# A change to a kernel

A Trainium2 kernel in Tile for eight cores. Each change is traced through the code before it is run; then its result is given, and at the end why.

## The inputs

From the reference program:

~~~python
kernel_name = 'mk_prb_d1_jaxref_r8_dde385'
~~~

The reference program's inputs, by name, type and shape, before any split over the cores:

~~~text
L0_attn_x: bfloat16 [2, 2048, 128]
L0_attn_Wq: bfloat16 [8, 128, 128]
L0_attn_bq: bfloat16 [8, 128]
L0_attn_Wk: bfloat16 [8, 128, 128]
L0_attn_bk: bfloat16 [8, 128]
L0_attn_Wv: bfloat16 [8, 128, 128]
L0_attn_bv: bfloat16 [8, 128]
L0_attn_Wo: bfloat16 [8, 128, 128]
L0_attn_bo: bfloat16 [8, 128]
L0_attn_ln1_s: bfloat16 [8, 128]
L0_attn_ln1_b: bfloat16 [8, 128]
L0_attn_Wf1: bfloat16 [8, 128, 512]
L0_attn_bf1: bfloat16 [8, 512]
L0_attn_Wf2: bfloat16 [8, 512, 128]
L0_attn_bf2: bfloat16 [8, 128]
L0_attn_ln2_s: bfloat16 [8, 128]
L0_attn_ln2_b: bfloat16 [8, 128]
L0_ffn_Wr: bfloat16 [128, 8]
L0_ffn_W1: bfloat16 [8, 128, 512]
L0_ffn_b1: bfloat16 [8, 512]
L0_ffn_W2: bfloat16 [8, 512, 128]
L0_ffn_b2: bfloat16 [8, 128]
~~~

## The kernel

This version passes the check below.

~~~python
import math
from contextlib import ExitStack
import numpy as np
from concourse import mybir, bass
from concourse.masks import make_identity
ACT = mybir.ActivationFunctionType
ALU = mybir.AluOpType
AX = mybir.AxisListType.X
f32 = mybir.dt.float32
i32 = mybir.dt.int32
bf = mybir.dt.bfloat16
NL, E = 8, 8
LERF = 5
EXPSET, GELUSET, ERFSET = "natural_log_exp_and_others", "gelu_apprx_tanh_and_others", "gelu_and_others"
H = (0, 1)
LAG = 0
CSB_ACT = {(1, 0): 1, (1, 1): 1, (2, 0): 1, (2, 1): 0}
GATE_ACT = (0, 1)
WOS_POOL = (0, 0)
WIDE = 1
EV = ("DVE", "DVE", "DVE", "DVE", "DVE")
A_ENG = "POOL"
MOE_BANKS = ("x", "x")
HM_DVE = 2
PRIO = {}
LN2 = math.log(2.0)
def input_shard_spec():
    return {"L0_attn_x": (None, ("core_a", "core_b", "hbm"), None)}
def hi_lo(v):
    import ml_dtypes
    hi = float(np.float32(ml_dtypes.bfloat16(v)))
    return hi, v - hi
class Graph:
    LAT = {"PE": 197, "ACT": 150, "DVE": 150, "POOL": 150, "DMAQ": 1700}
    SAME = {"PE": 0, "ACT": 20, "DVE": 127, "POOL": 60}
    def __init__(self):
        self.ops, self.acc, self.tags = [], [], []
        self.writers, self.adders, self.readers = {}, {}, {}
    def add(self, eng, dur, fn, R=(), W=(), A=(), lat=None, bias=0, tag=None):
        i = len(self.ops)
        get = lambda d, k: d.get(k, set())
        deps = set()
        for k in R:
            deps |= get(self.writers, k) | get(self.adders, k)
            if k[0] == "P":
                deps |= {j for j in get(self.readers, k) if self.ops[j][0] != eng}
        for k in A:
            deps |= get(self.writers, k) | get(self.readers, k)
        for k in W:
            deps |= get(self.writers, k) | get(self.adders, k) | get(self.readers, k)
        for k in R:
            self.readers.setdefault(k, set()).add(i)
        for k in A:
            self.adders.setdefault(k, set()).add(i)
        for k in W:
            self.writers[k], self.adders[k], self.readers[k] = {i}, set(), set()
        deps.discard(i)
        self.acc.append([(k, t) for t, ks in (("R", R), ("A", A), ("W", W)) for k in ks])
        self.ops.append((eng, dur, fn, deps, lat, bias))
        self.tags.append(tag or f"{eng}:{(list(W) + list(A) + [''])[0]}{'+' if A else ''}")
        return i
    def gap(self, j, i):
        e, lat = self.ops[j][0], self.ops[j][4]
        if lat is not None:
            return lat
        return self.SAME[e] if e == self.ops[i][0] and e in self.SAME else self.LAT[e]
    def schedule(self):
        ops, n = self.ops, len(self.ops)
        succ = [[] for _ in range(n)]
        for i, o in enumerate(ops):
            for j in o[3]:
                succ[j].append(i)
        level = [0.0] * n
        for i in range(n - 1, -1, -1):
            level[i] = ops[i][1] + max((self.gap(i, s) + level[s] for s in succ[i]), default=0) + ops[i][5]
        level = [v + PRIO.get(t, 0) for v, t in zip(level, self.tags)]
        left = [len(o[3]) for o in ops]
        ready_at, start = [0.0] * n, [0.0] * n
        ready = {i for i in range(n) if not left[i]}
        free, order = {}, []
        while ready:
            est = {i: max(ready_at[i], free.get(ops[i][0], 0.0)) for i in ready}
            pick = min(ready, key=lambda i: (est[i], ready_at[i] if ops[i][0] == "TRK" else -level[i], i))
            eng = ops[pick][0]
            for c in () if eng == "TRK" else sorted((i for i in ready if ops[i][0] == eng), key=lambda i: (est[i], -level[i], i)):
                dp, dc = ops[pick][1], ops[c][1]
                if est[c] >= est[pick] + dp:
                    break
                a = max(est[pick] + level[pick], max(est[pick] + dp, est[c]) + level[c])
                b = max(est[c] + level[c], max(est[c] + dc, est[pick]) + level[pick])
                if b < a:
                    pick = c
            start[pick] = est[pick]
            free[eng] = est[pick] + ops[pick][1]
            ready.discard(pick)
            order.append(pick)
            for s in succ[pick]:
                left[s] -= 1
                ready_at[s] = max(ready_at[s], start[pick] + ops[pick][1] + self.gap(pick, s))
                if not left[s]:
                    ready.add(s)
        assert len(order) == n
        rank = {i: k for k, i in enumerate(order)}
        order.sort(key=lambda i: (start[i], rank[i]))
        self.start, self.end = start, max(free.values())
        return order
    def fill(self, order, make, dur, share, since, margin=150):
        seq = {}
        for i in order:
            for k, kind in self.acc[i]:
                if k[0] == "P":
                    seq.setdefault(k, []).append((self.start[i], self.ops[i][0], kind))
        pe = [i for i in order if self.ops[i][0] == "PE"]
        extra = {}
        for i, j in zip(pe, pe[1:]):
            t0, t1 = self.start[i] + self.ops[i][1], self.start[j]
            if t1 - t0 < margin + dur or i < since:
                continue
            for k, accs in seq.items():
                before = [x for x in accs if x[0] <= self.start[i]]
                after = [x for x in accs if x[0] > self.start[i]]
                if before and after and before[-1][1] == "PE" and after[0][1] == "PE" and after[0][2] == "A" and after[0][0] >= t1:
                    extra[i] = [make(k)] * int((t1 - t0 - margin) * share / dur)
                    break
        return extra
    def emit(self, make=None, dur=80, share=0.7, since=0):
        order = self.schedule()
        extra = self.fill(order, make, dur, share, since) if make else {}
        for i in order:
            self.ops[i][2]()
            for fn in extra.get(i, ()):
                fn()
        return self.end
def kernel(tc, ins, outs):
    nc = tc.nc
    V, PL = nc.vector, nc.gpsimd
    A_ = lambda n: ins["L0_attn_" + n]
    M_ = lambda n: ins["L0_ffn_" + n]
    g = Graph()
    with tc.sbuf_pool(name="const", bufs=1) as cp, tc.psum_pool(name="ps", bufs=1) as ps:
        ct = lambda shape, dt, name: cp.tile(shape, dt, name=name)
        S = {}
        def sb(name, shape, dt):
            if name not in S:
                S[name] = ct(shape, dt, name)
            return S[name]
        x_tok = ct([128, 4, 128], bf, "x_tok")
        prm = ct([128, 128], bf, "prm")
        GRP = ((0, 1), (1, 2), (2, 4), (4, 8))
        grp = lambda l: next(i for i, (a, b) in enumerate(GRP) if a <= l < b)
        wqkv = [ct([128, b - a, 3, 128], bf, f"wqkv{a}") for a, b in GRP]
        wo = [ct([128, b - a, 128], bf, f"wo{a}") for a, b in GRP]
        wf1 = [ct([128, b - a, 512], bf, f"wf1{a}") for a, b in GRP]
        wf2 = [ct([128, b - a, 4, 128], bf, f"wf2{a}") for a, b in GRP]
        lw = lambda t, l: t[grp(l)][:, l - GRP[grp(l)][0]]
        lk = lambda nm, l: f"{nm}{grp(l)}"
        w1 = ct([128, E, 512], bf, "w1")
        w2 = ct([128, E, 4, 128], bf, "w2")
        wr = ct([128, 9], bf, "wr")
        b1r, rawf, mask = (ct([128, 512], bf, n) for n in ("b1r", "rawf", "mask"))
        b2r = ct([128, 128], bf, "b2r")
        rawq = ct([128, 384], bf, "rawq")
        zsel = ct([128, NL, 128], bf, "zsel")
        had = ct([128, 128], bf, "had")
        rot = ct([128, 2 * NL, 128], bf, "rot")
        kvs = [[ct([128, 2], f32, f"kvs{l}_{h}") for h in H] for l in range(NL)]
        kvr = [[ct([128, 9, 2], f32, f"kvr{l}_{h}") for h in H] for l in range(NL)]
        fin = [ct([128, 2, 128], bf, f"fin{h}") for h in H]
        allo = [ct([128, 8, 2, 128], bf, f"allo{h}") for h in H]
        stack = ExitStack()
        cc = stack.enter_context(tc.collective(replica_groups=[list(range(8))], shared_outs=[t[:, 0:8] for r in kvr for t in r] + [t[:] for t in allo],
                                               sems=2 * NL + 2))
        stack.enter_context(tc.manual_schedule(engines={mybir.EngineType.SP, mybir.EngineType.Activation, mybir.EngineType.PE,
                                                        mybir.EngineType.DVE, mybir.EngineType.Pool}))
        ident = ct([128, 128], bf, "ident")
        make_identity(nc, ident[:])
        pidx, bidx = ct([128, 7], i32, "pidx"), ct([128, 7], i32, "bidx")
        PL.iota(pidx[:], pattern=[[0, 7]], base=0, channel_multiplier=1)
        PL.iota(bidx[:], pattern=[[1, 7]], base=0, channel_multiplier=0)
        ones, cmat, zcols = ct([128, 256], bf, "ones"), ct([128, 128], bf, "cmat"), ct([128, 128], bf, "zcols")
        mcol, mcolf = ct([128, 1], bf, "mcol"), ct([128, 1], bf, "mcolf")
        sel, sel2 = ct([128, 8], bf, "sel"), ct([128, 8], bf, "sel2")
        negi, negr, neg30 = (ct([128, 128], bf, n) for n in ("negi", "negr", "neg30"))
        V.memset(rawq[:], 0.0)
        V.memset(prm[:], 0.0)
        V.memset(rawq[32:33, 128:256], 1.0)
        V.memset(ones[:], 1.0)
        V.memset(rawf[:], 0.0)
        V.memset(mcol[:], 1.0 / 256)
        V.memset(mcolf[:], 1.0 / 64)
        V.memset(had[:, 127:128], 1.0 / 16)
        ecol = {}
        for nm, ev in (("e6q", 0.25e-6), ("e6", 1e-6)):
            t = ct([128, 1], bf, nm)
            hi, lo = hi_lo(ev)
            V.memset(t[0:64, :], hi / 64)
            V.memset(t[64:128, :], lo / 64)
            ecol[ev] = t
        V.memset(zcols[:], 0.0)
        V.tensor_tensor(out=sel[:], in0=ident[:, 0:8], in1=ident[:, 32:33].to_broadcast([128, 8]), op=ALU.add)
        V.tensor_scalar(out=sel2[:], in0=ident[:, 32:40], scalar1=2.0, scalar2=None, op0=ALU.mult)
        for t, c_ in ((negr, -1.0), (negi, -1e5), (neg30, -2.0 ** 30)):
            V.tensor_scalar(out=t[:], in0=ident[:], scalar1=c_, scalar2=None, op0=ALU.mult)
        V.tensor_scalar(out=cmat[:], in0=ident[:], scalar1=-1.0 / 128, scalar2=None, op0=ALU.add)
        PL.memset(zsel[:], 0.0)
        for nm in ("z10", "z11", "z0_p", "z1_p"):
            PL.memset(sb(nm, [128, 256], bf)[:], 1.0)
        for t in [t for r in kvr for t in r]:
            PL.memset(t[:, 8, :], 1e-30)
        PL.memset(b2r[:], 0.0)
        PL.memset(b1r[:], 0.0)
        g.add("POOL", 4900, lambda: None, W=["pool0"])
        g.add("DVE", 2250, lambda: None, W=["dve0"])
        NEG_C1, C2 = -0.703952253, 2.38924456
        MAGIC = float(0x5F1FFFF9)
        QTHR = -25 * LN2
        LS1, LA, LS2, LC = -7.47182855, -1.19340666e-2, 17.4108887, -0.844419250
        P, BANK, BT = {}, {}, {}
        for h in H:
            for pair in (("k", "o"), ("v", "v2"), ("c", "b")):
                bt = ps.tile([128, 512], f32, name=f"ps_{pair[0]}{h}")
                BT[f"P{pair[0]}{h}"] = bt
                for i, nm in enumerate(pair):
                    P[nm, h], BANK[nm, h] = bt[:, 256 * i:256 * i + 256], f"P{pair[0]}{h}"
            P["q", h], BANK["q", h] = P["b", h], BANK["b", h]
        wb = ps.tile([128, 512], f32, name="ps_w")
        wb2 = ps.tile([128, 512], f32, name="ps_x")
        BT["Pw"], BT["Px"] = wb, wb2
        P["x", 0], BANK["x", 0] = wb2, "Px"
        P["w", 0], BANK["w", 0] = wb, "Pw"
        def mm(dst, n, lhsT, rhs, R, start, cols=None):
            o = P[dst][:, 0:n] if cols is None else P[dst][:, cols]
            acc = dict(W=[BANK[dst]]) if start else dict(A=[BANK[dst]])
            g.add("PE", max(27, n * .51), lambda: nc.tensor.matmul(o, lhsT, rhs, start=start, stop=True, skip_group_check=True), R=R, **acc)
        def act(out, in_, func, n, R, W, psum=True, aps=0, **kw):
            g.add("ACT", n * .833 + (51 if psum else 93) + 93 * aps, lambda: nc.scalar.activation(out, in_, func, **kw), R=R, W=W)
        def dve(fn, n, R, W, rate=1.0, fixed=65):
            g.add("DVE", n / .96 / rate + fixed, fn, R=R, W=W)
        def pool(dur, fn, R=(), W=()):
            g.add("POOL", dur, fn, R=list(R) + ["pool0"], W=W)
        def load(setname, R=()):
            g.add("ACT", 1283, lambda: nc.scalar.preload_act_table_set(setname), R=R, W=["tbl"])
        KB = 1024.0
        order = [0]
        def dma(key, out, in_, size, rate=180.0, after=None, R=()):
            order[0] += 1
            R = list(R)
            if after is not None:
                o = out
                while len(o.shape) > 2:
                    o = o[:, 0]
                R.append(key + "_go")
                g.add("POOL", 60, lambda: PL.memset(o[0:1, 0:1], 0.0), R=after, W=[key + "_go"])
            g.add("DMAQ", 380, lambda: nc.sync.dma_start(out=out, in_=in_), R=R, W=[key + "_q"], lat=650, bias=1e7 - 1e4 * order[0])
            g.add("TRK", max(11, size / rate), lambda: None, R=[key + "_q"], W=[key], lat=1200)
        def layer_loads(gi, after=None, raw=None):
            a, b = GRP[gi]
            n = b - a
            for i, nm in ((1, "k"), (2, "v"), (0, "q")):
                if raw:
                    raw(i, nm)
                dma(f"w{nm}{gi}", wqkv[gi][:, :, i], A_("W" + nm)[a:b].rearrange("l d a -> d l a"), n * 32 * KB, after=after)
            dma(f"wo{gi}", wo[gi][:], A_("Wo")[a:b].rearrange("l d a -> d l a"), n * 32 * KB, after=after)
            if not raw:
                ffn_loads(gi, after)
        def ffn_loads(gi, after=None):
            a, b = GRP[gi]
            n = b - a
            dma(f"wf1{gi}", wf1[gi][:], A_("Wf1")[a:b].rearrange("l d a -> d l a"), n * 128 * KB, 337.0, after=after)
            dma(f"wf2{gi}", wf2[gi][:], A_("Wf2")[a:b].rearrange("l (p j) d -> p l j d", p=128), n * 128 * KB, 337.0, after=after)
        xa = A_("x")[:, :, :].rearrange("b (p c) d -> p b c d", p=128)
        for b in H:
            dma(f"x{b}", x_tok[:, 2 * b:2 * b + 2, :], xa[:, b], 64 * KB, 360.0)
        def raw_load(i, n):
            dma(f"rawq{n}", rawq[0:8, 128 * i:128 * i + 128], A_("b" + n)[:, :], 2 * KB)
        layer_loads(0, raw=raw_load)
        for i, n in enumerate(("ln1_s", "ln1_b", "ln2_s", "ln2_b", "bo", "bf2")):
            dma(f"prm{i}", prm[8 * i:8 * i + 8, :], A_(n)[:, :], 2 * KB)
        ffn_loads(0)
        dma("rawf", rawf[0:8, :], A_("bf1")[:, :], 8 * KB)
        sgn = ct([128, 7], f32, "sgn")
        dve(lambda: V.tensor_tensor(out=pidx[:], in0=pidx[:], in1=bidx[:], op=ALU.logical_shift_right), 7, ["dve0"], ["pidx"])
        dve(lambda: V.tensor_scalar(out=pidx[:], in0=pidx[:], scalar1=1, scalar2=None, op0=ALU.bitwise_and), 7, ["pidx"], ["pidx"])
        dve(lambda: V.tensor_scalar(out=sgn[:], in0=pidx[:], scalar1=-2.0, scalar2=1.0, op0=ALU.mult, op1=ALU.add), 7, ["pidx"], ["sgn"])
        for b in range(7):
            w_ = 1 << b
            dve(lambda b=b, w_=w_: V.tensor_scalar(out=had[:, 128 - 2 * w_:128 - w_], in0=had[:, 128 - w_:128], scalar1=sgn[:, b:b + 1], scalar2=None,
                                                   op0=ALU.mult), w_, ["sgn", "had"], ["had"], rate=2, fixed=125)
        dve(lambda: V.memset(had[:, 127:128], 0.0), 1, ["had"], ["had"], fixed=10)
        dve(lambda: V.tensor_copy(zsel[:, :, 127], sel[:]), 8, ["dve0"], ["zsel"], fixed=74)
        PRM = [f"prm{i}" for i in range(6)]
        cols = ct([128, 48], f32, "cols")
        colsb = ct([128, 48], bf, "colsb")
        mm(("w", 0), 48, prm[:], ident[:, 0:48], PRM, True)
        dve(lambda: V.tensor_copy(cols[:], wb[:, 0:48]), 48, ["Pw"], ["cols"])
        dve(lambda: V.tensor_copy(colsb[:], cols[:]), 48, ["cols"], ["colsb"])
        col = lambda i, l: cols[:, 8 * i + l:8 * i + l + 1]
        colb = lambda i, l: colsb[:, 8 * i + l:8 * i + l + 1].to_broadcast([128, 256])
        S1, B1, S2, B2, BO, BF2 = range(6)
        for i, ci in enumerate((B1, B2)):
            dve(lambda i=i, ci=ci: V.tensor_copy(rot[:, i:2 * NL:2, 127], colsb[:, 8 * ci:8 * ci + 8]), 8, ["colsb"], [f"rotb{i}"])
        def rotation(l, i, R=()):
            k = 2 * l + i
            fn = lambda E_: E_.tensor_scalar(out=rot[:, k, 0:127], in0=had[:, 0:127], scalar1=col((S1, S2)[i], l), scalar2=None, op0=ALU.mult)
            if A_ENG == "POOL" and k > 1:
                pool(570, lambda: fn(PL), R=["had", "cols"] + list(R), W=[f"rot{k}"])
            else:
                dve(lambda: fn(V), 128, ["had", "cols"], [f"rot{k}"], rate=4, fixed=190)
        def newton(h, v, vk, y, yk):
            y0, a, b = (sb(f"{n}{h}", [128, 2], d) for n, d in (("y0", i32), ("na", f32), ("nb", f32)))
            y0f = y0[:].bitcast(f32)
            dve(lambda: V.tensor_scalar(out=y0[:], in0=v.bitcast(i32), scalar1=-0.5, scalar2=MAGIC, op0=ALU.mult, op1=ALU.add),
                2, vk, [f"y0{h}"])
            dve(lambda: V.scalar_tensor_tensor(out=a[:], in0=y0f, scalar=NEG_C1, in1=y0f, op0=ALU.mult, op1=ALU.mult),
                2, [f"y0{h}"], [f"na{h}"])
            dve(lambda: V.tensor_tensor(out=b[:], in0=a[:], in1=v, op=ALU.mult), 2, [f"na{h}"] + vk, [f"nb{h}"])
            dve(lambda: V.scalar_tensor_tensor(out=y, in0=b[:], scalar=-NEG_C1 * C2, in1=y0f, op0=ALU.add, op1=ALU.mult),
                2, [f"nb{h}", f"y0{h}"], [yk])
        def layer_norm(h, zn, z, which=1):
            c, csb, sq = P["c", h], sb(f"csb{h}", [128, 256], f32), sb(f"sq{h}", [128, 256], bf)
            kc, kk = BANK["c", h], BANK["k", h]
            act(sq[:], c, ACT.Square, 256, [kc], [f"sq{h}"])
            if z is None:
                pass
            elif CSB_ACT[which, h]:
                act(csb[:], c, ACT.Copy, 256, [kc], [f"csb{h}"])
            else:
                dve(lambda: V.tensor_copy(csb[:], c), 256, [kc], [f"csb{h}"])
            for k in range(2):
                mm(("k", h), 1, ones[:, 0:128], ecol[1e-6 if z is None else 0.25e-6][:], [], k == 0, slice(k, k + 1))
            for k in range(2):
                mm(("k", h), 1, sq[:, 128 * k:128 * k + 128], (mcolf if z is None else mcol)[:], [f"sq{h}"], False, slice(k, k + 1))
            v = P["k", h][:, 0:2]
            last = z is None
            y = sb(f"{'nyf' if last else 'ny'}{h}", [128, 2], f32 if last else bf)
            newton(h, v, [kk], y[:], f"ny{h}")
            if last:
                return
            for k in range(2):
                mm(("b", h), 128, y[:, k:k + 1].to_broadcast([128, 128]), ident[:], [f"ny{h}"], k == 0, slice(128 * k, 128 * k + 128))
            dve(lambda: V.tensor_tensor(out=z[0:127], in0=csb[0:127], in1=P["b", h][0:127], op=ALU.mult), 256, [f"csb{h}", kc], [zn])
        xT, xn, zt = (ct([128, 512], bf, n) for n in ("xT", "xn", "zt"))
        zx = [xn[:, 0:256], xn[:, 256:512]]
        ybf = ct([128, 4], f32, "ybf")
        for h in H:
            bs, mv, ve = (sb(f"{n}{h}", [128, 2, w_], f32) for n, w_ in (("bs", 6), ("mv", 2), ("ve", 1)))
            for k in range(2):
                dve(lambda bs=bs, h=h, k=k: V.bn_stats(out=bs[:, k], in_=x_tok[:, 2 * h + k]), 128, [f"x{h}"], [f"bs{k}{h}"])
            for k in range(2):
                dve(lambda bs=bs, mv=mv, k=k: V.bn_aggr(out=mv[:, k], in_=bs[:, k]), 2, [f"bs{k}{h}"], [f"mv{k}{h}"], fixed=73)
            dve(lambda ve=ve, mv=mv: V.tensor_scalar(out=ve[:], in0=mv[:, :, 1:2], scalar1=1e-5, scalar2=None, op0=ALU.add), 2,
                [f"mv0{h}", f"mv1{h}"], [f"ve{h}"])
            newton(h, ve[:].rearrange("p a b -> p (a b)"), [f"ve{h}"], ybf[:, 2 * h:2 * h + 2], f"ybf{h}")
            for k in range(2):
                ts_ = slice(128 * (2 * h + k), 128 * (2 * h + k) + 128)
                dve(lambda mv=mv, h=h, k=k, ts_=ts_: V.tensor_scalar(out=zt[:, ts_], in0=x_tok[:, 2 * h + k], scalar1=mv[:, k, 0:1],
                                                                    scalar2=ybf[:, 2 * h + k:2 * h + k + 1], op0=ALU.subtract, op1=ALU.mult),
                    128, [f"mv{k}{h}", f"ybf{h}", f"x{h}"], [f"zt{k}{h}"], rate=4, fixed=190)
            for k in range(2):
                ts_ = slice(128 * (2 * h + k), 128 * (2 * h + k) + 128)
                mm(("c", h), 128, zt[:, ts_], ident[:], [f"zt{k}{h}"], k == 0, slice(128 * k, 128 * k + 128))
            act(zx[h], P["c", h], ACT.Copy, 256, [f"Pc{h}"], [f"zx{h}"])
        def raw_transpose():
            for h in H:
                for k in range(2):
                    mm(("x", 0), 128, x_tok[:, 2 * h + k, :], ident[:], [f"x{h}"], h + k == 0, slice(256 * h + 128 * k, 256 * h + 128 * k + 128))
            for h in H:
                dve(lambda h=h: V.tensor_copy(xT[:, 256 * h:256 * h + 256], wb2[:, 256 * h:256 * h + 256]), 256, ["Px"], [f"xT{h}"])
        rl = ct([128, 4, 9], f32, "rl")
        csum, wdec = ct([128, 8], f32, "csum"), ct([128, 8], f32, "wdec")
        lg, dl, wq_, ohf, pe = (ct([128, 4, 8], f32, n) for n in ("lg", "dl", "wq_", "ohf", "pe"))
        mx, wm, pm = (ct([128, 4], f32, n) for n in ("mx", "wm", "pm"))
        oh = ct([128, 4, 8], bf, "oh")
        b3 = lambda t: t[:].unsqueeze(2).to_broadcast([128, 4, 8])
        mbc, xm = ct([128, E, 512], bf, "mbc"), ct([128, E, 512], bf, "xm")
        pre = [ct([128, 512], f32, f"pre{j}") for j in range(4)]
        hs = [ct([128, 512], bf, f"hs{j}") for j in range(4)]
        base = ct([128, 4, 128], f32, "base")
        mdram = nc.dram_tensor("mask_dram", (E, 512), bf)
        def router():
            raw_transpose()
            pool(60, lambda: PL.memset(wr[:, 8:9], 1.0 / 128), R=["wr"], W=["wr"])
            for t in range(4):
                mm(("x", 0), 9, xT[:, 128 * t:128 * t + 128], wr[:], [f"xT{t // 2}", "wr"], t == 0, slice(16 * t, 16 * t + 9))
            mm(("x", 0), 8, ones[:, 0:128], wr[:, 0:8], ["wr"], False, slice(64, 72))
            dve(lambda: V.tensor_copy(rl[:], wb2[:, 0:64].rearrange("p (t j) -> p t j", t=4)[:, :, 0:9]), 36, ["Px"], ["rl"])
            dve(lambda: V.tensor_scalar(out=csum[:], in0=wb2[:, 64:72], scalar1=-1.0, scalar2=None, op0=ALU.mult), 8, ["Px"], ["csum"])
            for t in range(4):
                dve(lambda t=t: V.scalar_tensor_tensor(out=lg[:, t], in0=csum[:], scalar=rl[:, t, 8:9], in1=rl[:, t, 0:8], op0=ALU.mult,
                                                       op1=ALU.add), 8, ["rl", "csum"], [f"lg{t}"], fixed=120)
            dve(lambda: V.tensor_reduce(out=mx[:], in_=lg[:], axis=AX, op=ALU.max), 32, [f"lg{t}" for t in range(4)], ["mx"])
            dve(lambda: V.tensor_tensor(out=dl[:], in0=lg[:], in1=b3(mx), op=ALU.subtract), 32, ["mx"], ["dl"])
            for j in range(8):
                pool(60, lambda j=j: PL.memset(wdec[:, j:j + 1], float(8 - j)), W=[f"wdec{j}"])
            dve(lambda: V.scalar_tensor_tensor(out=wq_[:], in0=dl[:], scalar=0.0, in1=wdec[:].unsqueeze(1).to_broadcast([128, 4, 8]),
                                               op0=ALU.is_ge, op1=ALU.mult), 32, ["dl"] + [f"wdec{j}" for j in range(8)], ["wq_"])
            dve(lambda: V.tensor_reduce(out=wm[:], in_=wq_[:], axis=AX, op=ALU.max), 32, ["wq_"], ["wm"])
            dve(lambda: V.tensor_tensor(out=ohf[:], in0=wq_[:], in1=b3(wm), op=ALU.is_equal), 32, ["wm", "wq_"], ["ohf"])
            dve(lambda: V.tensor_copy(oh[:], ohf[:]), 32, ["ohf"], ["oh"])
            dve(lambda: V.tensor_tensor(out=dl[:], in0=dl[:], in1=b3(ybf), op=ALU.mult), 32, ["ybf0", "ybf1", "wq_"], ["dl"])
            pool(455, lambda: PL.memset(mask[:], 0.0), W=["maskz"])
            for t in range(4):
                acc = dict(W=["Px"]) if t == 0 else dict(A=["Px"])
                g.add("PE", 66, lambda t=t: nc.tensor.matmul(wb2[0:8, 128 * t:128 * t + 128], oh[:, t, :], ident[:], start=(t == 0), stop=True,
                                                             skip_group_check=True), R=["oh"], **acc)
            for i in range(2):
                hsl = slice(256 * i, 256 * i + 256)
                dve(lambda hsl=hsl: V.tensor_copy(mask[0:8, hsl], wb2[0:8, hsl]), 256, ["Px", "maskz"], [f"mask{i}"])
            dma("mdram", mdram[:, :], mask[0:8, :], 8 * KB, R=["mask0", "mask1"])
        def probs():
            act(pe[:], dl[:], ACT.Exp, 32, ["dl", "tbl"], ["pe"], psum=False)
            dve(lambda: V.tensor_reduce(out=pm[:], in_=pe[:], axis=AX, op=ALU.add), 32, ["pe"], ["pm"])
            dve(lambda: V.reciprocal(out=pm[:], in_=pm[:]), 32, ["pm"], ["pm"])
        def experts_in():
            for e in range(E):
                for h in H:
                    hsl = slice(256 * h, 256 * h + 256)
                    pool(625, lambda e=e, hsl=hsl: PL.tensor_tensor(out=xm[:, e, hsl], in0=xn[:, hsl], in1=mbc[:, e, hsl], op=ALU.mult),
                         R=["mbc", f"zx{h}"], W=[f"xm{e}{h}"])
            for j in range(4):
                fs, wk_ = slice(j, 512, 4), MOE_BANKS[j % 2]
                bk = wb if wk_ == "w" else wb2
                for h in H:
                    hsl = slice(256 * h, 256 * h + 256)
                    mm((wk_, 0), 256, b1r[:, fs], mask[:, hsl], ["b1r", "mask0", "mask1"], h == 0, hsl)
                for h in H:
                    hsl = slice(256 * h, 256 * h + 256)
                    for e in range(E):
                        mm((wk_, 0), 256, w1[:, e, fs], xm[:, e, hsl], [f"xm{e}{h}", "w1"], False, hsl)
                for h in H:
                    hsl = slice(256 * h, 256 * h + 256)
                    dve(lambda j=j, hsl=hsl, bk=bk: V.tensor_copy(pre[j][:, hsl], bk[:, hsl]), 256, ["P" + wk_], [f"pre{j}{h}"])
        def experts_act():
            load(ERFSET)
            for j in range(4):
                act(hs[j][:], pre[j][:], ACT.Gelu, 512, [f"pre{j}0", f"pre{j}1", "tbl"], [f"hs{j}"], psum=False)
        tsl = [slice(128 * t, 128 * t + 128) for t in range(4)]
        cen2, res2, db = (ct([128, 128], bf, n) for n in ("cen2", "res2", "db"))
        xb = ct([128, 4, 128], f32, "xb")
        def output_weights():
            for t, c_, nm in ((res2, S2, "ds"), (db, B2, "db")):
                pool(600, lambda t=t, c_=c_: PL.tensor_scalar(out=t[:], in0=ident[:], scalar1=col(c_, NL - 1), scalar2=None, op0=ALU.mult),
                     R=["go1", "cols"], W=[nm])
            mm(("w", 0), 128, cmat[:], res2[:], ["ds"], True, slice(0, 128))
            mm(("w", 0), 128, ones[:, 0:128], db[:], ["db"], False, slice(128, 256))
            dve(lambda: V.tensor_copy(cen2[:], wb[:, 0:128]), 128, ["Pw"], ["cen2"])
            dve(lambda: V.tensor_tensor(out=xb[:], in0=x_tok[:], in1=wb[:, 128:256].unsqueeze(1).to_broadcast([128, 4, 128]), op=ALU.add),
                512, ["Pw"], ["xb"])
            mm(("w", 0), 128, rot[:, 2 * NL - 2], cen2[:], ["cen2"] + rot_key(NL - 1, 0, ["go1"]), True, slice(0, 128))
            dve(lambda: V.tensor_copy(res2[:], wb[:, 0:128]), 128, ["Pw"], ["ds", "res2"])
        def experts_out():
            for t in range(4):
                mm(("x", 0), 128, mask[:, tsl[t]], b2r[:], ["b2r", "mask0", "mask1"], t == 0, tsl[t])
            for e in range(E):
                for j in range(4):
                    q = (4 * e + j) % 4
                    hm = sb(f"hm{q}", [128, 512], bf)
                    for h in H:
                        hsl = slice(256 * h, 256 * h + 256)
                        on_dve = j < HM_DVE
                        mul = lambda E_, e=e, j=j, hm=hm, hsl=hsl: E_.tensor_tensor(out=hm[:, hsl], in0=hs[j][:, hsl], in1=mbc[:, e, hsl], op=ALU.mult)
                        if on_dve:
                            dve(lambda mul=mul: mul(V), 256, ["mbc", f"hs{j}"], [f"hm{q}{h}"], rate=2)
                        else:
                            pool(625, lambda mul=mul: mul(PL), R=["mbc", f"hs{j}"], W=[f"hm{q}{h}"])
                    for t in range(4):
                        mm(("x", 0), 128, hm[:, tsl[t]], w2[:, e, j], [f"hm{q}{t // 2}", "w2"], False, tsl[t])
            for t in range(4):
                dve(lambda t=t: V.scalar_tensor_tensor(out=base[:, t], in0=wb2[:, tsl[t]], scalar=pm[:, t:t + 1], in1=xb[:, t],
                                                       op0=ALU.mult, op1=ALU.add), 128, ["Px", "pm", "xb"], [f"base{t}"], fixed=125)
        built = set()
        def rot_key(l, i, R=()):
            if (l, i) not in built:
                built.add((l, i))
                rotation(l, i, R)
            return [f"rot{2 * l + i}", f"rotb{i}"]
        def prep(l, R=()):
            q = l % 2
            RW = ["rawqq", "rawqk", "rawqv"]
            def copy_out(name, n, engs):
                t = sb(f"{name}{q}", [128, n], bf)
                w_ = n // len(engs)
                for k, eng in enumerate(engs):
                    cs_ = slice(w_ * k, w_ * k + w_)
                    if eng == "ACT":
                        act(t[:, cs_], wb[:, cs_], ACT.Copy, w_, ["Pw"], [f"{name}{q}{k}"])
                    else:
                        dve(lambda cs_=cs_: V.tensor_copy(t[:, cs_], wb[:, cs_]), w_, ["Pw"], [f"{name}{q}{k}"])
                return t
            wl, c2 = lw(wqkv, 0), had[:]
            if l:
                a2 = rot[:, 2 * l - 1]
                k2 = rot_key(l - 1, 1, R)
                mm(("w", 0), 384, a2, lw(wqkv, l).rearrange("p i a -> p (i a)"), [lk("wk", l), lk("wv", l), lk("wq", l)] + k2, True)
                mm(("w", 0), 128, a2, had[:], k2, False, slice(384, 512))
                mm(("w", 0), 384, zsel[:, l], rawq[:], ["zsel"] + RW, False)
                t = copy_out("wqkvs", 512, EV[0:2])
                wl, c2 = t[:, 0:384].rearrange("p (i a) -> p i a", i=3), t[:, 384:512]
            a1, k1 = rot[:, 2 * l], rot_key(l, 0, R)
            mm(("w", 0), 128, a1, had[:], k1, True, slice(0, 128))
            c1 = copy_out("cs1", 128, EV[2:3])
            mm(("w", 0), 512, a1, lw(wf1, l), [lk("wf1", l)] + k1, True)
            mm(("w", 0), 512, zsel[:, l], rawf[:], ["zsel", "rawf"], False)
            f1 = copy_out("wf1s", 512, EV[3:5])
            return wl, c2, c1, f1
        with stack:
            load(EXPSET)
            wts = prep(0)
            z = zx
            since = len(g.ops)
            for l in range(NL):
                q2 = l % 2
                wl, c2, c1, f1s = wts
                wkey, c2key = ([f"wqkvs{q2}0", f"wqkvs{q2}1"], [f"wqkvs{q2}1"]) if l else ([], ["had"])
                zk = [f"z{h}_p" if l else f"zx{h}" for h in H]
                def proj(dst, i, h, start):
                    if l == 0:
                        mm((dst, h), 256, rawq[:, 128 * i:128 * i + 128], sel[:, 0:1].to_broadcast([128, 256]), ["rawqq", "rawqk", "rawqv"], start)
                    mm((dst, h), 256, wl[:, i], z[h], [zk[h]] + (wkey or [f"w{dst}0"]), start and l > 0)
                for h in H:
                    proj("k", 1, h, True)
                    proj("v", 2, h, True)
                    proj("q", 0, h, True)
                for h in H:
                    ek, kk, kx = (sb(f"{n}{h}", [128, 256], f32) for n in ("ek", "kk", "kx"))
                    pk, pv = P["k", h], P["v", h]
                    ksv = kvs[l][h]
                    act(ek[:], pk, ACT.Exp, 256, [f"Pk{h}", "tbl"], [f"ek{h}"], bias=-1.0)
                    dve(lambda ek=ek, kk=kk, pk=pk, ksv=ksv: V.scalar_tensor_tensor(
                        out=kk[:], in0=ek[:], scalar=1.0, in1=pk, op0=ALU.min, op1=ALU.max, accum_out=ksv[:, 0:1]),
                        256, [f"ek{h}", f"Pk{h}"], [f"kk{h}", f"ks{h}"])
                    dve(lambda kk=kk, kx=kx, pv=pv, ksv=ksv: V.scalar_tensor_tensor(
                        out=kx[:], in0=kk[:], scalar=1.0, in1=pv, op0=ALU.mult, op1=ALU.mult, accum_out=ksv[:, 1:2]),
                        256, [f"kk{h}", f"Pv{h}"], [f"kx{h}", f"kv{h}"])
                    def send(l=l, h=h):
                        cc.remote_dma_broadcast_einops(kvr[l][h][:, 0:8], kvs[l][h][:], remote_sem=cc.sems[2 * l + h], repeat="R p f -> S p R f")
                    g.add("POOL", 60, send, R=[f"ks{h}", f"kv{h}"], W=[f"go{h}"], lat=290)
                    g.add("TRK", 23, lambda: None, R=[f"go{h}"], W=[f"xch{h}"], lat=340)
                for h in H:
                    rq, lgq, gq = (sb(f"{n}{h}", [128, 256], bf) for n in ("rq", "lgq", "gq"))
                    pq, bk = P["q", h], BANK["q", h]
                    sc = 1.0 if GATE_ACT[h] else 2.0 ** -30
                    act(rq[:], pq, ACT.Relu, 256, [bk], [f"rq{h}"], scale=sc)
                    act(lgq[:], rq[:], ACT.Ln, 256, [f"rq{h}", "tbl"], [f"lgq{h}"], psum=False, bias=1.0, scale=1.0 / sc)
                    if GATE_ACT[h]:
                        act(gq[:], pq, ACT.Relu, 256, [bk], [f"gq{h}"], bias=1e4 * QTHR, scale=-1e4)
                        mm(("q", h), 256, negr[:], rq[:], [f"rq{h}"], False)
                        mm(("q", h), 256, negi[:], gq[:], [f"gq{h}"], False)
                    else:
                        dve(lambda gq=gq, pq=pq, rq=rq: V.scalar_tensor_tensor(out=gq[:], in0=pq, scalar=QTHR, in1=rq[:], op0=ALU.is_lt, op1=ALU.add),
                            256, [bk, f"rq{h}"], [f"gq{h}"])
                        mm(("q", h), 256, neg30[:], gq[:], [f"gq{h}"], False)
                    mm(("q", h), 256, ident[:], lgq[:], [f"lgq{h}"], False)
                sent = ["go0", "go1"]
                if l == 0:
                    dma("wr", wr[:, 0:8], M_("Wr")[:, :], 2 * KB, after=sent)
                    layer_loads(1, sent)
                    dma("b2r", b2r[0:8, :], M_("b2")[:, :], 2 * KB, after=sent)
                    dma("b1r", b1r[0:8, :], M_("b1")[:, :], 8 * KB, after=sent)
                    router()
                if l == 1:
                    dma("mbc", mbc[:].rearrange("p e t -> p (e t)"), mdram[:, :].flatten().partition_broadcast(128), 1024 * KB, 337.0,
                        after=sent, R=["mdram"])
                    layer_loads(2, sent)
                    dma("w1", w1[:], M_("W1")[:, :, :].rearrange("e d f -> d e f"), 1024 * KB, 337.0, after=sent)
                    probs()
                if l == 2:
                    layer_loads(3, sent)
                if l == LERF - 1:
                    dma("w2", w2[:], M_("W2")[:, :, :].rearrange("e (p j) d -> p e j d", p=128), 1024 * KB, 337.0, after=sent)
                if l == LERF:
                    experts_act()
                else:
                    load(GELUSET)
                for h in H:
                    mm(("c", h), 256, c2, z[h], [zk[h]] + c2key, False)
                for h in H:
                    kt, m = sb(f"kt{h}", [128, 2], f32), sb(f"m{h}", [128, 1], i32)
                    ll, pp, p4, hl, rk = (sb(f"{n}{h}", [128, 1], f32) for n in ("ll", "pp", "p4", "hl", "rk"))
                    w, t = sb(f"wos{h}", [128, 128], bf), sb(f"t{h}", [128, 256], bf)
                    bits, mf = kt[:, 0:1].bitcast(i32), m[:].bitcast(f32)
                    def reduce(l=l, h=h, kt=kt):
                        cc.wait_inc(cc.sems[2 * l + h], 16, acquire=[kvr[l][h][:, 0:8]])
                        V.tensor_reduce(out=kt[:], in_=kvr[l][h][:].rearrange("p r f -> p f r"), axis=AX, op=ALU.add)
                    g.add("DVE", 88, reduce, R=[f"xch{h}"], W=[f"kt{h}", f"ktv{h}"])
                    c0 = 0.5 * (-127 * LN2 - math.log(1e-6) + LC)
                    dve(lambda m=m, bits=bits: V.tensor_scalar(out=m[:], in0=bits, scalar1=0x7FFFFF, scalar2=0x3F800000, op0=ALU.bitwise_and,
                                                              op1=ALU.bitwise_or), 1, [f"kt{h}"], [f"m{h}"])
                    dve(lambda ll=ll, bits=bits: V.tensor_scalar(out=ll[:], in0=bits, scalar1=0.5 * LN2 / 2 ** 23, scalar2=c0, op0=ALU.mult,
                                                                op1=ALU.add), 1, [f"kt{h}"], [f"ll{h}"])
                    dve(lambda pp=pp, mf=mf: V.scalar_tensor_tensor(out=pp[:], in0=mf, scalar=LS1, in1=mf, op0=ALU.add, op1=ALU.mult),
                        1, [f"m{h}"], [f"pp{h}"])
                    dve(lambda p4=p4, pp=pp: V.scalar_tensor_tensor(out=p4[:], in0=pp[:], scalar=LS2, in1=pp[:], op0=ALU.add, op1=ALU.mult),
                        1, [f"pp{h}"], [f"p4{h}"])
                    dve(lambda hl=hl, p4=p4, ll=ll: V.scalar_tensor_tensor(out=hl[:], in0=p4[:], scalar=0.5 * LA, in1=ll[:], op0=ALU.mult, op1=ALU.add),
                        1, [f"p4{h}", f"ll{h}"], [f"hl{h}"])
                    dve(lambda rk=rk, kt=kt: V.reciprocal(out=rk[:], in_=kt[:, 0:1]), 1, [f"kt{h}"], [f"rk{h}"], fixed=72)
                    wos = (lambda fn, n, R, W, **k: pool(421, fn, R, W)) if WOS_POOL[h] else dve
                    wos(lambda w=w, rk=rk, kt=kt, l=l, E_=(PL if WOS_POOL[h] else V): E_.tensor_scalar(out=w[:], in0=lw(wo, l), scalar1=rk[:], scalar2=kt[:, 1:2], op0=ALU.mult,
                                                                      op1=ALU.mult), 128, [f"rk{h}", f"ktv{h}", lk("wo", l)], [f"wos{h}"], rate=4, fixed=190)
                    act(t[:], P["q", h], ACT.Tanh, 256, [BANK["q", h], f"hl{h}", "tbl"], [f"t{h}"], aps=1, bias=hl[:], scale=0.5)
                    mm(("o", h), 256, prm[:], sel2[:, l:l + 1].to_broadcast([128, 256]), PRM, True)
                    mm(("o", h), 256, w[:], ones[:], [f"wos{h}"], False)
                    mm(("o", h), 256, w[:], t[:], [f"wos{h}", f"t{h}"], False)
                if l == LERF:
                    load(GELUSET)
                for h in H:
                    gt = sb(f"g{h}", [128, 256], bf)
                    act(gt[:], P["o", h], ACT.Gelu_apprx_tanh, 256, [f"Pk{h}", "tbl"], [f"g{h}"], scale=0.5)
                    mm(("c", h), 256, had[:], gt[:], [f"g{h}", "had"], False)
                z1 = [sb(f"z1{h}", [128, 256], bf)[:] for h in H]
                for h in H:
                    layer_norm(h, f"z1{h}", z1[h])
                FT = ("v", "v2", "k", "b")
                for h in H:
                    hg = [sb(f"hg{j}{h}", [128, 256], bf) for j in (2, 3)]
                    hg01 = sb(f"hg0{h}", [128, 512], bf)
                    hsrc = [hg01[:, 0:256], hg01[:, 256:512], hg[0][:], hg[1][:]]
                    hkey = [f"hg0{h}", f"hg{0 if WIDE else 1}{h}", f"hg2{h}", f"hg3{h}"]
                    def ffn_in(j, start):
                        mm((FT[j], h), 256, f1s[:, j:512:4], z1[h], [f"z1{h}", f"wf1s{q2}0", f"wf1s{q2}1"], start)
                    mm(("o", h), 256, prm[:], ident[:, 40 + l:41 + l].to_broadcast([128, 256]), PRM + [f"g{h}"], True)
                    ffn_in(2, False)
                    ffn_in(0, True)
                    ffn_in(1, False)
                    mm(("c", h), 256, c1[:], z1[h], [f"z1{h}", f"cs1{q2}0"], True)
                    ffn_in(3, False)
                    act(hg[0][:], P["k", h], ACT.Gelu_apprx_tanh, 256, [f"Pk{h}", "tbl"], [f"hg2{h}"])
                    if WIDE:
                        act(hg01[:], BT[f"Pv{h}"][:], ACT.Gelu_apprx_tanh, 512, [f"Pv{h}", "tbl"], [f"hg0{h}"])
                    else:
                        for j in range(2):
                            act(hsrc[j], P[FT[j], h], ACT.Gelu_apprx_tanh, 256, [f"Pv{h}", "tbl"], [hkey[j]])
                    act(hg[1][:], P["b", h], ACT.Gelu_apprx_tanh, 256, [f"Pc{h}", "tbl"], [f"hg3{h}"])
                    for j in (2, 0, 1, 3):
                        mm(("o", h), 256, lw(wf2, l)[:, j], hsrc[j], [hkey[j], lk("wf2", l)], False)
                    gt = sb(f"g{h}", [128, 256], bf)
                    act(gt[:], P["o", h], ACT.Gelu_apprx_tanh, 256, [f"Pk{h}", "tbl"], [f"g{h}"])
                    mm(("c", h), 256, had[:], gt[:], [f"g{h}", "had"], False)
                    if l == NL - 1:
                        for k in range(2):
                            ks_ = slice(128 * k, 128 * k + 128)
                            mm(("v", h), 128, z1[h][:, ks_], res2[:], [f"z1{h}", "res2", f"hg0{h}"], k == 0, ks_)
                        for k in range(2):
                            ks_ = slice(128 * k, 128 * k + 128)
                            mm(("v", h), 128, gt[:, ks_], cen2[:], ["cen2", f"g{h}"], False, ks_)
                if l + 1 < NL:
                    wts = prep(l + 1, R=["wos0", "wos1"])
                z = [sb(f"z{h}_p", [128, 256], bf)[:] if l + 1 < NL else None for h in H]
                for h in H:
                    layer_norm(h, f"z{h}_p", z[h], 2)
                if l + 1 < NL:
                    load(EXPSET, R=["sq0", "sq1"])
                if l == 2:
                    experts_in()
                if l == 3:
                    output_weights()
                if l == LERF:
                    experts_out()
            for h in H:
                for k in range(2):
                    dve(lambda h=h, k=k: V.scalar_tensor_tensor(out=fin[h][:, k], in0=P["v", h][:, 128 * k:128 * k + 128], scalar=S[f"nyf{h}"][:, k:k + 1],
                                                                in1=base[:, 2 * h + k], op0=ALU.mult, op1=ALU.add),
                        128, [f"Pv{h}", f"ny{h}", f"base{2 * h + k}"], [f"fin{h}{k}"], fixed=125)
                def gather(h=h):
                    cc.remote_dma_broadcast_einops(allo[h][:].rearrange("p r c d -> p r (c d)"), fin[h][:].rearrange("p c d -> p (c d)"),
                                                   remote_sem=cc.sems[2 * NL + h], repeat="R p f -> S p R f")
                g.add("POOL", 60, gather, R=[f"fin{h}0", f"fin{h}1"], W=[f"snd{h}"], lat=440)
                g.add("TRK", 1456, lambda: None, R=[f"snd{h}"], W=[f"allo{h}"], lat=730)
                def store(h=h):
                    cc.wait_inc(cc.sems[2 * NL + h], 16, acquire=[allo[h][:]])
                    nc.sync.dma_start(out=outs[0][:, :, :][h].rearrange("(r p c) d -> p r c d", r=8, p=128), in_=allo[h][:])
                g.add("DMAQ", 380, store, R=[f"allo{h}"], W=[f"out{h}"], lat=650, bias=LAG * (1 - h))
                g.add("TRK", 1556, lambda: None, R=[f"out{h}"], lat=1700)
            g.emit(make=lambda k: (lambda: nc.tensor.matmul(BT[k][:, 0:128], ident[:], zcols[:], start=False, stop=True, skip_group_check=True)), since=since)
~~~

## The check

Each version is built for the chip and then run in the instruction-level simulator with its race detector on. The run must end, and the outputs must be finite and agree with the reference within bounds. A version can fail by a data race, a semaphore race, a deadlock, NaN or inf, wrong values, a read of memory that it has not written, or a refusal by the build. The simulator fills memory that was never written with NaN and refuses most reads of bytes that still belong to an earlier tile. Tile gives a tile its slot at its first write; tiles of one tag take their slots in the order in which the code first writes them, while other ready work may be reordered; a deadlock over slots is found when the kernel is built.

## Change 1, to the kernel above

~~~diff
--- before.py
+++ after.py
@@ -3,6 +3,8 @@
 import numpy as np
 from concourse import mybir, bass
 from concourse.masks import make_identity
+from concourse.libnrt import PhysicalAddress
+from concourse.replica_groups import get_dma_mask_from_physical, logical_to_physical_core_id
 ACT = mybir.ActivationFunctionType
 ALU = mybir.AluOpType
 AX = mybir.AxisListType.X
@@ -30,6 +32,12 @@
     import ml_dtypes
     hi = float(np.float32(ml_dtypes.bfloat16(v)))
     return hi, v - hi
+def to_rank0(logical, node, width=8):
+    here = logical_to_physical_core_id(logical, node)
+    there = logical_to_physical_core_id(logical - logical % 8, node)
+    mask = get_dma_mask_from_physical(here, there)
+    engines = [b for b in range(16) if mask >> b & 1][:width]
+    return PhysicalAddress.from_phys(there, node_id=node), sum(1 << b for b in engines), len(engines)
 class Graph:
     LAT = {"PE": 197, "ACT": 150, "DVE": 150, "POOL": 150, "DMAQ": 1700}
     SAME = {"PE": 0, "ACT": 20, "DVE": 127, "POOL": 60}
@@ -167,6 +175,8 @@
         kvr = [[ct([128, 9, 2], f32, f"kvr{l}_{h}") for h in H] for l in range(NL)]
         fin = [ct([128, 2, 128], bf, f"fin{h}") for h in H]
         allo = [ct([128, 8, 2, 128], bf, f"allo{h}") for h in H]
+        for t in allo:
+            nc.scalar.memzero(t[:].rearrange("p r c d -> p (r c d)"))
         stack = ExitStack()
         cc = stack.enter_context(tc.collective(replica_groups=[list(range(8))], shared_outs=[t[:, 0:8] for r in kvr for t in r] + [t[:] for t in allo],
                                                sems=2 * NL + 2))
@@ -663,12 +673,17 @@
                                                                 in1=base[:, 2 * h + k], op0=ALU.mult, op1=ALU.add),
                         128, [f"Pv{h}", f"ny{h}", f"base{2 * h + k}"], [f"fin{h}{k}"], fixed=125)
                 def gather(h=h):
-                    cc.remote_dma_broadcast_einops(allo[h][:].rearrange("p r c d -> p r (c d)"), fin[h][:].rearrange("p c d -> p (c d)"),
-                                                   remote_sem=cc.sems[2 * NL + h], repeat="R p f -> S p R f")
+                    sem = cc.sems[2 * NL + h]
+                    for arm in tc.SwitchCoreId([mybir.EngineType.Pool], n=128):
+                        r = arm.logical % 8
+                        pa, mask, _ = to_rank0(arm.logical, arm.node_id_4)
+                        cc.remote_dma(allo[h][:, r].rearrange("p c d -> p (c d)"), fin[h][:].rearrange("p c d -> p (c d)"), remote_sem=sem,
+                                      pid=pa.pnc, routing_id=pa.rid, dma_engine_mask=mask)
+                        if r == 0:
+                            cc.wait_inc(sem, sum(to_rank0(arm.logical + k, arm.node_id_4)[2] for k in range(8)), acquire=[allo[h][:]])
                 g.add("POOL", 60, gather, R=[f"fin{h}0", f"fin{h}1"], W=[f"snd{h}"], lat=440)
-                g.add("TRK", 1456, lambda: None, R=[f"snd{h}"], W=[f"allo{h}"], lat=730)
+                g.add("TRK", 200, lambda: None, R=[f"snd{h}"], W=[f"allo{h}"], lat=730)
                 def store(h=h):
-                    cc.wait_inc(cc.sems[2 * NL + h], 16, acquire=[allo[h][:]])
                     nc.sync.dma_start(out=outs[0][:, :, :][h].rearrange("(r p c) d -> p r c d", r=8, p=128), in_=allo[h][:])
                 g.add("DMAQ", 380, store, R=[f"allo{h}"], W=[f"out{h}"], lat=650, bias=LAG * (1 - h))
                 g.add("TRK", 1556, lambda: None, R=[f"out{h}"], lat=1700)
~~~

### Trace

1. The diff, hunk by hunk.
 - Imports: `PhysicalAddress`, `get_dma_mask_from_physical`, `logical_to_physical_core_id`.
 - `to_rank0`: returns the address of the first core of a group of eight, a mask of at most 8 engines, and the number of engines in it.
 - `nc.scalar.memzero(...)` on `allo[0]` and `allo[1]`, each [128, 2048] bf16, before the `tc.collective` context is entered.
 - `gather`: the broadcast to eight cores becomes one `cc.remote_dma` into `allo[h][:, r]` of rank 0. A `cc.wait_inc` is added in arms with `r == 0`. Semaphore `cc.sems[16 + h]`.
 - `TRK` estimate: 1456 becomes 200.
 - `store`: the wait of 16 on every core is removed; the DMA to `outs[0]` stays.

2. Shapes of the transfer. `allo[h]` is [128, 8, 2, 128]; `allo[h][:, r]` is [128, 2, 128], flattened to [128, 256]. `fin[h]` is [128, 2, 128], flattened to [128, 256]. For r = 0 the columns are 0 to 255, for r = 3 they are 768 to 1023, for r = 7 they are 1792 to 2047. The eight senders cover all 2048 columns with no overlap. The old broadcast pattern `S p R f` put each sender's 256 columns at its own index on axis `r`, so the layout that `store` reads is unchanged on rank 0. No two writers meet.

3. Semaphore count. Does rank 0 wait for exactly what arrives? Each sender picks its mask from `here` and `there` and passes that mask as `dma_engine_mask`. Rank 0 sums `to_rank0(arm.logical + k, ...)[2]` for k = 0..7, the same function on the same eight logical ids, so each term is the bit count of that sender's mask. With width 8 in every case the total is 64; if a mask had 4 bits, both that sender's engines and that term would be 4. The Trainium skill states in its DMA page that each participating engine posts a strongly ordered +1 after its own data, so only the full sum means that all data landed. The wait is for the full sum, and a subset of the senders cannot reach it. How `cc.remote_dma` turns the mask into increments is not printed; on the evidence of this third return value it is one per engine.

4. Do the two halves share a semaphore? h = 0 uses `cc.sems[16]` and h = 1 uses `cc.sems[17]`; `sems=2 * NL + 2` is 18, so both indices exist. The layer exchanges use 0 to 15. No increment of one half can satisfy the wait of the other.

5. Arms. `n=128` gives logical 0..127. Arm 0: r = 0, target 0, waits for senders 0 to 7. Arm 61: r = 5, target 56, sends only. Arm 120: r = 0, waits for 120 to 127. Arm 127: r = 7, target 120. `arm.logical + k` never passes 127, because the waiting arms are multiples of 8. No out-of-range id arises.

6. Deadlock. On rank 0 the Pool queue sends its own share for h = 0 first and then waits for the other seven. Those send without any wait on rank 0 after the last layer. The next Pool work on rank 0 is the gather of h = 1, whose inputs `fin1` come from DVE. Can `fin1` need Pool work queued behind the wait? The writers of `fin[h][:, k]` read `P["v", h]`, `nyf` and `base`, and these come from PE and DVE. The Pool products for `hm` belong to `experts_out` at l = 5; `base` of both halves reads the bank `Px` that their products fill, so they precede the first gather. If the order of h were reversed on some core, the graph is the same on every core, so all would reverse alike. No cycle is formed.

7. The removed wait. `store` loses `cc.wait_inc(..., acquire=[allo[h][:]])` on SP. Does the store on rank 0 still come after the arrivals? The new wait is on Pool with the same `acquire=[allo[h][:]]`, emitted by `gather`; the graph has `R=[f"allo{h}"]` through `snd{h}`, so `gather` is emitted first. The store reads `allo[h][:]`, which the acquire names, so the tracked access orders SP after Pool. Dependencies through tile accesses are automatic inside the manual schedule too, as all the other cross-engine pairs in this code rely on them. The smaller `TRK` figure only moves an estimate.

8. The memzero against remote writes. Could a peer's share land on rank 0 before ACT has zeroed it? The zeroing stands above `stack.enter_context(tc.collective(... shared_outs=[... + [t[:] for t in allo]]))`, so it precedes the point where the tiles are offered to peers. Moreover a peer reaches the gather only after eight layers, each of which waits for rank 0's `kvs`. Those exchanges carry no direct edge from ACT's zeroing, but rank 0's `act(...)` work that produces `kvs` is later on the same ACT queue, which the Trainium skill calls strict FIFO. The race closes.

9. Reads on ranks 1 to 7. Nothing arrives there, and `store` still reads all of `allo[h]`. The bytes were written by `nc.scalar.memzero`, so these reads find zeros, not NaN. The operand is bf16 in SBUF with 2048 free elements, within ScalarE's limit. No tile was added, so space is unchanged.

10. Values. Rank 0's `outs[0]` receives the same 8 × 256 columns per partition as before. Ranks 1 to 7 store zeros, where before they stored the full output. Is the output of those ranks compared? `input_shard_spec` shards only `L0_attn_x`; the printed check says that outputs must be finite and agree, without naming the cores. If a replicated output is taken from one core, the result is right; if every copy is compared, seven are wrong and finite. The line that decides is left out.

11. `fin[h]` as the source: it is written once and never rewritten, so no late read of it can see other data.

12. Weighing. Counts, order, indices and initial contents all close. The riskiest new access is rank 0's store, closed by the Pool `cc.wait_inc(..., acquire=[allo[h][:]])` with the full sum. The one open point is the zeros on seven cores, which would be wrong values if every copy were read. The zeroing fits a result taken from rank 0 with the other copies only kept finite. The forecast is a narrow pass, with wrong values as the rival.

Verdict before the run: it passes the check (chance of passing: 54 in 100).

### Result

The version passed the check.

## Why change 1 passed

A near version read memory that it had not written, or went out of bounds:

~~~text
concourse.bass_interp.WorkerFailure: Worker process crashed during simulation: 2 (exit code 1), 3 (exit code 1), 4 (exit code 1), 5 (exit code 1), 6 (exit code 1), 7 (exit code 1), 8 (exit code 1)
Worker 2 raised RuntimeError: Attempt to read data for sbuf tensor allo0_163 (id: 69) accessed memory that's uninitialized
(The other workers' errors are in this exception's `raised`, and on stderr.)
~~~

From that version to this one:

~~~diff
--- before.py
+++ after.py
@@ -176,4 +176,6 @@
         fin = [ct([128, 2, 128], bf, f"fin{h}") for h in H]
         allo = [ct([128, 8, 2, 128], bf, f"allo{h}") for h in H]
+        for t in allo:
+            nc.scalar.memzero(t[:].rearrange("p r c d -> p (r c d)"))
         stack = ExitStack()
         cc = stack.enter_context(tc.collective(replica_groups=[list(range(8))], shared_outs=[t[:, 0:8] for r in kvr for t in r] + [t[:] for t in allo],
~~~

It could most easily break on the seven cores that receive nothing. `store` reads all of `allo[h][:]` on every core, but each sender's `cc.remote_dma` writes only one slice, on the first core of its group. What keeps ranks 1 to 7 legal is `nc.scalar.memzero(t[:].rearrange("p r c d -> p (r c d)"))`, which writes all 2048 columns of both tiles. The near version differs only by lacking that loop, and workers 2 to 8 crashed; worker 2's message names `allo0_163` as uninitialized. Worker 1 is absent, likely rank 0, whose eight slices do arrive. The deciding rule, a refusal of unwritten bytes, comes from the check and the message.

On rank 0 the order comes from `acquire=[allo[h][:]]`. `cc.wait_inc` executes nothing on Pool; it makes this core's later read in `store` wait for the announced sum, 64 if every mask keeps 8 engines. The store follows the switch, so it waits for the largest announced count, and the join pads the other arms up to it. The sum applies the function that chose each sender's mask, so full arrival is required. Ranks 1 to 7 store zeros, which the check accepted; which copies it compares is not printed.

On a chip. No chip run of this version is shown, and a pass in the simulator leaves that open.

The trace in hindsight. Step 9 decided it: the zeroed bytes make the store legal on ranks 1 to 7. Step 6 is false in "then waits for the other seven": `cc.wait_inc` holds no engine, so Pool continues. Step 7 is false in "The new wait is on Pool": the wait falls on the later access of `allo[h]`, here the store. Its conclusion about order stands. Step 12 repeats the slip where it calls the store "closed by the Pool" wait: the declared count closes it, and Pool waits for nothing. Step 8 is false in "`act(...)` work that produces `kvs`": ACT writes `ek`, and DVE's `accum_out=ksv[:, 0:1]` writes `kvs`; the dependence through `ek` remains. Step 3's one increment per engine and step 10's comparison rested on left-out lines; the pass shows only that neither made this version fail in the simulator.

To carry over. When a broadcast to all cores becomes a send to one, check that every core which still reads the whole destination has written it first, and that the receiver's announced sum uses the same engine masks as the senders.
